# A change to a kernel

A Trainium2 kernel in raw Bass. Each change is traced through the code before it is run; then its result is given, and at the end why.

## The inputs

From the reference program:

~~~python
kernel_name = 'mk_decoder_preln_d1_seqx_r4_98bcc9'
~~~

The reference program's inputs, by name, type and shape:

~~~text
x: float32 [1, 2048, 256]
ctx_1024: float32 [1, 1601, 256]
L0_attn_Wq: float32 [256, 256]
L0_attn_Wk: float32 [256, 256]
L0_attn_Wv: float32 [256, 256]
L0_attn_Wo: float32 [256, 256]
L0_attn_Wg1: float32 [256, 16]
L0_attn_Wg2: float32 [16, 256]
L0_attn_norm_w: float32 [256]
L0_xattn_W_q: float32 [256, 256]
L0_xattn_b_q: float32 [256]
L0_xattn_W_k: float32 [256, 256]
L0_xattn_b_k: float32 [256]
L0_xattn_W_v: float32 [256, 256]
L0_xattn_b_v: float32 [256]
L0_xattn_W_o: float32 [256, 256]
L0_xattn_b_o: float32 [256]
L0_ffn_keys: float32 [16, 256]
L0_ffn_w1: float32 [16, 1024, 256]
L0_ffn_b1: float32 [16, 1024]
L0_ffn_w2: float32 [16, 256, 1024]
L0_ffn_b2: float32 [16, 256]
L0_ffn_rw: float32 [16, 256]
L0_ffn_rb: float32 [16]
~~~

## The kernel

This version passes the check below. Parts that the changes do not touch are left out, as marked.

~~~python
from contextlib import ExitStack
import numpy as np
import concourse.bass as bass
from concourse import mybir
ALU = mybir.AluOpType
ACT = mybir.ActivationFunctionType
F32 = mybir.dt.float32
BF16 = mybir.dt.bfloat16
U32 = mybir.dt.uint32
I32 = mybir.dt.int32
AX_X = mybir.AxisListType.X
P = 128
N = 2048
D = 256
KD = D // P
H = 16
HD = D // H
BLK = 512
NB = N // BLK
CH = 128
NC = BLK // CH
FT = 2 * D // P
HPT = H // FT
KEYS = 1601
KT = -(-KEYS // P)
KEYP = KT * P
KPART = KEYP // 4
EXP = 16
TOPK = 4
F = 1024
# ... lines 31 to 61 left out
def decoder_layer(nc, d):
    with ExitStack() as ctx:
        def sb(name, shape, dt=F32):
            return ctx.enter_context(nc.sbuf_tensor(name, shape, dt))
        def sem(name):
            return ctx.enter_context(nc.semaphore(name))
        psum = ctx.enter_context(nc.psum_tensor("psum", [P, 8, BLK], F32))
        x_t = sb("x_t", [P, KD, N])
        const = sb("const", [P, 6, P])
        mean_w, ident, causal = const[:, 0, :], const[:, 1, :], const[:, 2, :]
        own_state, expert_no, head_rows, half_rows = const[:, 3, 0:64], const[:, 3, 64:64 + EXP], const[:, 3, 96:96 + HPT], const[:, 4, 0:2]
        eps_ln = sb("eps_ln", [P, 1])
        eps_rms = sb("eps_rms", [P, 1])
        ones = sb("ones", [P, BLK])
        cent = sb("cent", [P, KD, BLK])
        sq = sb("sq", [P, KD, BLK])
        lnv = sb("lnv", [P, BLK])
        rstd = sb("rstd", [P, BLK])
        xn = sb("xn", [P, KD, BLK])
# ... lines 81 to 83 left out
        x_wo = sb("x_wo", [P, KD, D])
        x_wq = sb("x_wq", [P, KD, D])
        x_bq = sb("x_bq", [P, KD])
        x_bo = sb("x_bo", [P, KD])
# ... lines 88 to 94 left out
        n_dram = nc.dram_tensor("minus_ones", (P * BLK // 2,), BF16, kind="Internal").ap()
        k_dram = nc.dram_tensor("k_parts", (3, D, KEYP), BF16, kind="Internal").ap()
        Q_PART, K_PART = (0, 0, 1, 1, 0, 2), (0, 1, 0, 1, 2, 0)
        NPR = len(Q_PART)
        SHIFT = NPR * HD
        assert SHIFT == 96
        kps, kk_in, kp0, kr0, kp1, kp2, k_out, k_sqd, k_lps, k_lmax, k_neg, ld_wk = (sem("k_" + n) for n in (
            "kps", "kk_in", "kp0", "kr0", "kp1", "kp2", "out", "sqd", "lps", "lmax", "neg", "ld_wk"))
        a_sems = []
        with ExitStack() as st, nc.Block() as block:
# ... lines 105 to 148 left out
            s_mean = sema("mean"); s_cent = sema("cent"); s_sq = sema("sq"); s_var = sema("var")
            s_lnv = sema("lnv"); s_rstd = sema("rstd"); s_xn = sema("xn")
# ... lines 151 to 186 left out
            def _(pool):
# ... lines 188 to 191 left out
                def padded_values(i):
                    for u in range(2):
                        pool.wait_ge(s_vpl, 2 * i + u + 1)
                        src = v_pl[:, 2 * u:2 * u + 2, 0:D].rearrange("p c (h e d) -> p c h e d", e=2, d=HD)
# ... lines 196 to 223 left out
            def _(act):
# ... lines 225 to 289 left out
                def context_keys(i):
                    for t in range(KD):
# ... lines 292 to 294 left out
                        act.activation(kk[:, t, i * KPART:(i + 1) * KPART], psum[:, 5 + t, 0:KPART], ACT.Identity,
                                       bias=x_bk[:, t:t + 1]).then_inc(kk_in, 1)
# ... lines 297 to 336 left out
            def _(dve):
                def centred(b):
                    dve.wait_ge(s_mean, b + 1)
                    dve.tensor_tensor(cent[:], x_t[:, :, b * BLK:(b + 1) * BLK], psum[:, 3:4, :].to_broadcast([P, KD, BLK]),
                                      ALU.subtract).then_inc(s_cent, 1)
                def normalised(b):
                    dve.wait_ge(s_rstd, b + 1)
                    dve.wait_ge(s_cent, b + 1)
                    dve.tensor_tensor(xa[:, b % 2], cent[:], rstd[:].unsqueeze(1).to_broadcast([P, KD, BLK]), ALU.mult).then_inc(s_xn, 1)
# ... lines 346 to 495 left out
            def _(pe):
                def mean(b):
                    for k in range(KD):
                        mm = pe.matmul(psum[:, 3, :], mean_w, x_t[:, k, b * BLK:(b + 1) * BLK], start=k == 0, stop=k == KD - 1)
                    mm.then_inc(s_mean, 1)
                def variance(b):
                    pe.wait_ge(s_sq, b + 1)
                    for k in range(KD):
                        mm = pe.matmul(psum[:, 4, :], mean_w, sq[:, k, :], start=k == 0, stop=k == KD - 1)
                    mm.then_inc(s_var, 1)
# ... lines 506 to 673 left out
        k_op = arena[:].bitcast(BF16).rearrange("p (h n) -> p h n", h=H)
# ... lines 675 to 677 left out
        q_dram = nc.dram_tensor("q_parts", (3, D, N), BF16, kind="Internal").ap()
        m_dram = nc.dram_tensor("shifts", (NB, H, BLK), BF16, kind="Internal").ap()
        s_qop = [sem("b_qop_%d" % g) for g in range(4)]
# ... lines 681 to 685 left out
        def load_query_shifts(sp, i, g, landed):
            heads = slice(4 * g, 4 * g + 4)
            sp.dma_start(q_op[SHIFT:SHIFT + 1, heads], m_dram[bass.ds(i, 1), heads]).then_inc(landed, 16)
        MAX_BOUND = 40.0
        exact = sb("exact", [1, 1], I32)
        with ExitStack() as st, nc.Block() as block:
            def sbk(name, shape, dt=F32):
                return st.enter_context(nc.sbuf_tensor(name, shape, dt))
            x_bv = sbk("x_bv", [P, D])
# ... lines 695 to 701 stand in the diff
            b_all = sbk("b_all", [H, 1])
            b_low = sbk("b_low", [H, 1])
# ... lines 704 to 733 stand in the diff
            @block.scalar
            def _(act):
                def squares(b):
                    act.wait_ge(s_cent, b + 1)
                    if b > 0:
                        act.wait_ge(s_var, b)
                    act.activation(sq[:], cent[:], ACT.Square).then_inc(s_sq, 1)
# ... lines 741 to 747 left out
                def queries(b):
                    for t in range(KD):
# ... lines 750 to 752 left out
                        act.activation(qq[:, t, :], psum[:, 2 + t, :], ACT.Identity, bias=q_bias[:, t:t + 1],
                                       scale=float(HD) ** -0.5).then_inc(s_qq, 1)
                    act.wait_ge(s_qq, KD * b + KD)
                    if b > 0:
                        act.wait_ge(s_qlp, b)
                    act.activation(q_sq[:], qq[:], ACT.Square).then_inc(s_qsq, 1)
                def shifts(b):
                    act.wait_ge(s_btop, b + 1)
# ... lines 761 to 766 stand in the diff
                for b in range(NB):
# ... lines 768 to 775 left out
            def _(dve):
                def centred(b):
                    dve.wait_ge(s_mean, b + 1)
                    dve.tensor_tensor(cent[:], x_t[:, :, b * BLK:(b + 1) * BLK], psum[:, 0:1, :].to_broadcast([P, KD, BLK]),
                                      ALU.subtract).then_inc(s_cent, 1)
                def normalised(b):
                    dve.wait_ge(s_rstd, b + 1)
                    dve.wait_ge(s_cent, b + 1)
                    if b > 0:
                        dve.wait_ge(s_qps, KD * b)
# ... lines 786 to 802 stand in the diff
                    dve.wait_ge(s_qlen, b + 1)
                    dve.tensor_reduce(b_top[:, b:b + 1], q_len[:, b, :], AX_X, ALU.max).then_inc(s_btop, 1)
                def values(kt):
                    rows = min(P, KEYS - kt * P)
                    dve.wait_ge(vps, kt + 1)
                    for e in range(2):
                        dve.tensor_tensor(v_pad[0:rows, kt].rearrange("p (u e j) d -> p u e j d", u=2, e=2)[:, :, e, :, HD * e:HD * e + HD],
                                          psum[0:rows, 4 + kt % 2, 0:D].rearrange("p (u e j d) -> p u e j d", u=2, e=2, d=HD)[:, :, e],
# ... lines 811 to 843 left out
            def _(pe):
                def mean(b):
                    if b > 0:
                        pe.wait_ge(s_lnv, b)
                    for k in range(KD):
                        mm = pe.matmul(psum[:, 0, :], mean_w, x_t[:, k, b * BLK:(b + 1) * BLK], start=k == 0, stop=k == KD - 1)
                    mm.then_inc(s_mean, 1)
                def variance(b):
                    pe.wait_ge(s_sq, b + 1)
                    for k in range(KD):
                        mm = pe.matmul(psum[:, 0, :], mean_w, sq[:, k, :], start=k == 0, stop=k == KD - 1)
                    mm.then_inc(s_var, 1)
# ... lines 856 to 870 left out
                def values(kt):
                    rows = min(P, KEYS - kt * P)
# ... lines 873 to 881 left out
                for b in range(NB):
                    variance(b)
# ... lines 884 to 886 left out
                    if b + 1 < NB:
                        mean(b + 1)
                    lengths(b)
# ... lines 890 to 895 stand in the diff
            mx_t = st.enter_context(nc.sbuf_tensor("mx_t", [H, BLK], BF16))
            x_q, x_ms, x_mx, x_mt, x_mn, x_out = (sem("x_" + n) for n in ("q", "ms", "mx", "mt", "mn", "out"))
# ... lines 898 to 903 stand in the diff
                            sp.dma_start(q_all[r * HD:(r + 1) * HD], q_dram[n].rearrange("(h j) n -> j h n", j=HD)[:, :, bass.ds(i * BLK, BLK)]).then_inc(x_q, 16)
                        sp.wait_ge(x_mn, i + 1)
                        sp.dma_start(m_dram[bass.ds(i, 1)].rearrange("o h n -> (o h) n"), mx_t[:]).then_inc(x_out, 16)
# ... lines 907 to 918 left out
            def _(dve):
                with dve.If(dve.value_load(exact[0:1, 0:1], min_val=0, max_val=1)):
                    with dve.Fori(0, NB) as i:
                        turned = dve.to_reg(i)
# ... lines 923 to 961 left out
        with ExitStack() as st:
            def sbb(name, shape, dt=F32):
                return st.enter_context(nc.sbuf_tensor(name, shape, dt))
# ... lines 965 to 967 left out
            on = sbb("on", [P, KD, BLK])
            sums_row = [[HD] * 32, [0] * 32]
            GR = KT * 4
            s_sc, s_ex, s_pv, s_os, s_dn, s_rd, s_odd, s_on, s_wps, s_x2 = (sem("b_" + n) for n in (
                "sc", "ex", "pv", "os", "dn", "rd", "odd", "on", "wps", "x2"))
            rconst = sbb("rconst", [P, NC * EXP + EXP + TILES + TT + 1])
            seg = rconst[:, 0:NC * EXP]
            region = rconst[:, NC * EXP:NC * EXP + EXP]
            tile_no = rconst[:, NC * EXP + EXP:NC * EXP + EXP + TILES]
            tok_no = rconst[:, NC * EXP + EXP + TILES:]
# ... lines 978 to 989 stand in the diff
            lg = sbb("lg", [P, NC, EXP])
            top = sbb("top", [P, NC, 8])
            tix = sbb("tix", [P, NC, 8], U32)
            tif = sbb("tif", [P, NC, TOPK])
            wx = sbb("wx", [P, NC, TOPK])
            wsum = sbb("wsum", [P, NC])
            oh = sbb("oh", [P, NC, TOPK, EXP])
            pick = sbb("pick", [P, NC, TOPK, EXP])
            chosen = sbb("chosen", [P, EXP, NC])
            upto = sbb("upto", [P, EXP, NC])
            base = sbb("base", [P, EXP])
            pos = sbb("pos", [P, EXP, NC])
            slot = sbb("slot", [P, NC, TOPK])
            slot_i = sbb("slot_i", [P, NC, TOPK], I32)
            slot_t = sbb("slot_t", [P, NC, TOPK])
            entry = sbb("entry", [P, NC, TOPK, 2])
            need_i = sbb("need_i", [P, EXP], I32)
            need = sbb("need", [P, EXP])
            ends = sbb("ends", [P, EXP])
# ... lines 1009 to 1021 stand in the diff
            w1 = arena[:, 0:2 * W1].rearrange("p (a n) -> p a n", a=2)
# ... lines 1023 to 1029 left out
            idx = sbb("idx", [P, 8], U32)
            yb = sbb("yb", [P, D])
# ... lines 1032 to 1034 left out
            l_xg = [seme("ld_xg_%d" % n) for n in range(4)]
            s_idx = seme("idx"); s_xt = seme("xt"); s_xgt = seme("xgt"); s_hp = seme("hp"); s_hid = seme("hid"); s_yp = seme("yp")
# ... lines 1037 to 1050 stand in the diff
                with sp.Fori(0, NB - 1) as i:
                    for g in range(4):
                        sp.wait_ge(s_sc, 2 * GR * i + 2 * KT * (g + 1))
                        load_query_parts(sp, i + 1, g)
                        load_query_shifts(sp, i + 1, g, s_qop[g])
                def expert(t):
                    return sp.value_load(e_int[0:1, bass.ds(t, 1)], min_val=0, max_val=EXP - 1)
# ... lines 1058 to 1092 left out
                sp.dma_start(d["out"].rearrange("o n c -> (o n) c"), y_rows[0:N]).then_inc(out_done, 16)
                sp.wait_ge(out_done, 16)
# ... lines 1095 to 1121 stand in the diff
                                                    in_=entry[:, c, k, :], in_offset=None).then_inc(s_scat, 16)
                pool.wait_ge(s_zout, 32)
                pool.wait_ge(s_yout, 16 * NB)
                pool.wait_ge(s_xout, 16 * NB)
                def gather(t, a):
                    at = pool.value_load(place[0:1, bass.ds(t, 1)], min_val=0, max_val=2 * SPAN - 2)
                    pool.tensor_copy(idx[:, a:a + 1], slots[:, bass.ds(at, 1)].bitcast(U32)).then_inc(s_idx, 1)
# ... lines 1129 to 1133 left out
                def add(t, a):
# ... lines 1135 to 1144 left out
                with pool.Fori(0, TILES // 8) as i:
                    for a in range(8):
# ... lines 1147 to 1149 left out
                        add(t, a)
                for t in range(TILES // 8 * 8, TILES):
                    if t + G < TILES:
                        pool.wait_ge(s_xt, t + 1)
                        gather(t + G, (t + G) % 8)
# ... lines 1155 to 1165 stand in the diff
                def steps(i, first):
                    for n in range(GR):
                        for e in range(2):
# ... lines 1169 to 1171 left out
                            if step >= 3:
                                act.wait_ge(s_pv, step - 2)
# ... lines 1174 to 1187 stand in the diff
                        act.wait_ge(s_hp, 2 * t + b + 1)
                        for f in range(FF // 2 * b, FF // 2 * (b + 1)):
                            act.activation(hid[:, a, f, :], psum[:, 2 * a + b, (f % 4) * P:(f % 4 + 1) * P], ACT.Gelu,
                                           bias=w1[:, a, KD * F + f:KD * F + f + 1]).then_inc(s_hid, 1)
                act.preload_act_table_set("gelu_and_others")
                with act.Fori(0, TILES // 2) as i:
# ... lines 1194 to 1198 left out
            def _(dve):
# ... lines 1200 to 1202 left out
                def heads(i, g):
# ... lines 1204 to 1210 left out
                    if g % 2 == 0:
                        dve.scalar_tensor_tensor(out=on[:, g // 2, :], in0=osb[:, 0, :], scalar=half_rows[:, 0:1], in1=rden[:],
                                                 op0=ALU.mult, op1=ALU.mult).then_inc(s_on, 1)
                    else:
                        dve.scalar_tensor_tensor(out=rden[:], in0=osb[:, 1, :], scalar=half_rows[:, 1:2], in1=rden[:],
                                                 op0=ALU.mult, op1=ALU.mult).then_inc(s_odd, 1)
                        dve.wait_ge(s_odd, 2 * i + g // 2 + 1)
                        dve.wait_ge(s_on, 4 * i + g)
                        dve.tensor_tensor(on[:, g // 2, :], on[:, g // 2, :], rden[:], ALU.add).then_inc(s_on, 1)
# ... lines 1220 to 1252 stand in the diff
                    for c in range(NC):
                        dve.max(top[:, c, :], lg[:, c, :]).then_inc(s_top, 1)
                    ordered = dve.to_reg(2 * NC * j + NC)
                    dve.wait_ge(ld_const, 16)
                    dve.wait_ge(s_top, ordered)
                    for c in range(NC):
                        dve.max_index(tix[:, c, :], top[:, c, :], lg[:, c, :]).then_inc(s_top, 1)
                def choice(j):
                    dve.tensor_tensor(wx[:], top[:, :, 0:TOPK], top[:, :, 0:1].to_broadcast([P, NC, TOPK]), ALU.subtract).then_inc(s_gap, 1)
                    dve.wait_ge(s_top, 2 * NC * j + 2 * NC)
                    dve.tensor_copy(tif[:], tix[:, :, 0:TOPK]).then_inc(s_oh, 1)
                    dve.wait_ge(s_oh, 3 * j + 1)
                    dve.tensor_tensor(oh[:].rearrange("p t j e -> p (t j) e"),
                                      tif[:].rearrange("p t j -> p (t j)").unsqueeze(2).to_broadcast([P, NC * TOPK, EXP]),
                                      expert_no.unsqueeze(1).to_broadcast([P, NC * TOPK, EXP]), ALU.is_equal).then_inc(s_oh, 1)
                    dve.wait_ge(s_oh, 3 * j + 2)
                    dve.tensor_reduce(chosen[:], oh[:].rearrange("p t j e -> p e t j"), AX_X, ALU.add).then_inc(s_oh, 1)
                def entries(j):
                    dve.wait_ge(s_scat, 16 * NC * TOPK * j)
                    dve.tensor_copy(entry[:, :, :, 0:1].bitcast(U32),
                                    tok_no[:, bass.ds(j * NC, NC)].unsqueeze(2).unsqueeze(3).to_broadcast([P, NC, TOPK, 1])).then_inc(s_entry, 1)
                    dve.wait_ge(s_exp, j + 1)
                    dve.tensor_reduce(wsum[:], wx[:], AX_X, ALU.add).then_inc(s_wsum, 1)
                    dve.wait_ge(s_wsum, 2 * j + 1)
                    dve.reciprocal(wsum[:], wsum[:]).then_inc(s_wsum, 1)
                    dve.wait_ge(s_wsum, 2 * j + 2)
# ... lines 1279 to 1287 stand in the diff
                    dve.tensor_tensor(pos[:], pos[:], within, ALU.add).then_inc(s_within, 1)
                    dve.wait_ge(s_within, 5 * j + 3)
                    dve.tensor_tensor(pos[:], pos[:], base[:].unsqueeze(2).to_broadcast([P, EXP, NC]), ALU.add).then_inc(s_within, 1)
                    dve.wait_ge(s_within, 5 * j + 4)
                    dve.tensor_tensor(base[:], base[:], upto[:, :, NC - 1], ALU.add).then_inc(s_within, 1)
                    dve.tensor_tensor(pick[:], oh[:], pos[:].rearrange("p e t -> p t e").unsqueeze(2).to_broadcast([P, NC, TOPK, EXP]),
                                      ALU.mult).then_inc(s_slot, 1)
# ... lines 1295 to 1298 left out
                    dve.wait_ge(s_slot, 7 * j + 3)
                    dve.tensor_scalar(slot_i[:], slot_i[:], 7, None, ALU.arith_shift_right).then_inc(s_slot, 1)
                    dve.wait_ge(s_slot, 7 * j + 4)
                    dve.tensor_scalar(slot_t[:], slot_i[:], float(1 - P * SPAN), None, ALU.mult).then_inc(s_slot, 1)
                    dve.wait_ge(s_slot, 7 * j + 5)
                    dve.scalar_tensor_tensor(out=slot_t[:], in0=slot[:], scalar=float(SPAN), in1=slot_t[:], op0=ALU.mult, op1=ALU.add).then_inc(s_slot, 1)
                    dve.wait_ge(s_slot, 7 * j + 6)
# ... lines 1306 to 1326 stand in the diff
                    sums(i, 3)
                    heads(i, 3)
# ... lines 1329 to 1351 stand in the diff
                dve.wait_ge(s_within, 5 * NB)
                dve.tensor_tensor(need[:], base[:], region, ALU.subtract).then_inc(s_etile, 1)
                dve.wait_ge(s_etile, 1)
                dve.tensor_scalar(need[:], need[:], float(P - 1), None, ALU.add).then_inc(s_etile, 1)
                dve.wait_ge(s_etile, 2)
                dve.tensor_copy(need_i[:], need[:]).then_inc(s_etile, 1)
                dve.wait_ge(s_etile, 3)
# ... lines 1359 to 1411 left out
            def _(pe):
                def scores(i, n):
                    g, kt = divmod(n, KT)
                    rows = min(P, KEYS - kt * P)
# ... lines 1416 to 1428 left out
                def weighted(i, n):
                    g, kt = divmod(n, KT)
                    rows = min(P, KEYS - kt * P)
# ... lines 1432 to 1434 left out
                    for j in range(4):
                        mm = pe.matmul(psum[32 * j:32 * j + 32, 6, :], v_pad[0:rows, kt, 4 * g + j, :], pr[0:rows, (GR * i + n) % 3, j, :],
                                       start=kt == 0, stop=kt == KT - 1)
                    mm.then_inc(s_pv, 1)
                def output(i, t):
                    pe.wait_ge(s_on, 4 * i + 4)
                    if t > 0:
                        pe.wait_ge(s_x2, KD * i + t)
# ... lines 1443 to 1499 stand in the diff
                        g, kt = divmod(n, KT)
                        scores(i, n)
                        if n > 0:
                            weighted(i, n - 1)
                        elif not first:
                            weighted(i - 1, GR - 1)
                        if first and n == 5:
                            key_lengths()
                        if first:
                            continue
                        j = i - 1
                        if n == 6:
# ... lines 1512 to 1532 stand in the diff
                for i in range(1, NB):
                    steps(i, False)
# ... lines 1535 to 1546 stand in the diff
                    s, rnd = (t % G, t // G + 1) if s is None else (s, rnd)
                    pe.wait_ge(l_xg[s], 16 * rnd)
                    for k in range(KD):
                        mm = pe.transpose(psum[:, 6 + s % 2, k * P:(k + 1) * P], xg[:, s, k * P:(k + 1) * P], ident)
                    mm.then_inc(s_xt, 1)
                def first(t, a, rnd):
# ... lines 1553 to 1560 left out
                def second(t, a, rnd):
                    pe.wait_ge(l_w2[a], 16 * rnd + 16)
                    pe.wait_ge(s_hid, FF * (t + 1))
                    for f in range(FF):
                        mm = pe.matmul(psum[:, 4 + a, 0:D], hid[:, a, f, :], w2[:, a, f, :], start=f == 0, stop=f == FF - 1)
# ... lines 1566 to 1571 stand in the diff
                with pe.Fori(0, LAST // G) as i:
                    for a in range(G):
                        t = G * i + a
                        pe.wait_ge(s_hid, FF * t)
                        first(t + 1, (a + 1) % 2, 2 * i + 1 + (a + 1) // 2)
# ... lines 1577 to 1585 left out
def layouts(i):
    rope, const = constants()
    def rows(w):
# ... lines 1589 to 1625 left out
~~~

## The check

Each version is built for the chip and then run in the instruction-level simulator with its race detector on. The run must end, and the outputs must be finite and agree with the reference within bounds. A version can fail by a data race, a semaphore race, a deadlock, NaN or inf, wrong values, a read of memory that it has not written, or a refusal by the build. The simulator fills memory that was never written with NaN and refuses most reads of bytes that still belong to an earlier tile.

## Change 1, to the kernel above

~~~diff
--- before.py
+++ after.py
@@ -695,7 +695,7 @@
             q_bias = sbk("q_bias", [P, KD])
             qq = sbk("qq", [P, KD, BLK])
             q_sq = sbk("q_sq", [P, KD, BLK])
-            qp = sbk("qp", [P, 3, KD, BLK], BF16)
+            qp = sbk("qp", [P, 2, 3, KD, BLK], BF16)
             q_len = sbk("q_len", [H, NB, BLK])
             shift = sbk("shift", [H, NB, BLK], BF16)
             b_top = sbk("b_top", [H, NB])
@@ -704,30 +704,30 @@
             k_row, vps, v_in, v_set, ld_bv = (sem("k_" + n) for n in ("row", "vps", "v_in", "v_set", "ld_bv"))
             s_mean, s_cent, s_sq, s_var, s_lnv, s_rstd, s_xn = (sem("q_" + n) for n in ("mean", "cent", "sq", "var", "lnv", "rstd", "xn"))
             s_bias, s_qps, s_qq, s_qp0, s_qr0, s_qp1, s_qp2 = (sem("q_" + n) for n in ("bias", "qps", "qq", "qp0", "qr0", "qp1", "qp2"))
-            s_qsq, s_qlp, s_qlen, s_btop, s_lnb, s_shift, s_bmax, s_few, s_flag, s_qout, s_mout = (sem("q_" + n) for n in (
-                "qsq", "qlp", "qlen", "btop", "lnb", "shift", "bmax", "few", "flag", "qout", "mout"))
+            s_qsq, s_qlp, s_qlen, s_btop, s_lnb, s_shift, s_bmax, s_few, s_flag, s_mout = (sem("q_" + n) for n in (
+                "qsq", "qlp", "qlen", "btop", "lnb", "shift", "bmax", "few", "flag", "mout"))
+            s_qout = [sem("q_qout_%d" % n) for n in range(2)]
+            def load_key_parts(engine, r):
+                engine.dma_start(k_op[r * HD:(r + 1) * HD], k_dram[K_PART[r]].rearrange("(h j) n -> j h n", j=HD)[:, :, 0:KEYS]).then_inc(k_row, 16)
             @block.sync
             def _(sp):
                 sp.dma_start(x_bv[:], d["x_bv"].partition_broadcast(P)).then_inc(ld_bv, 16)
                 sp.wait_ge(k_out, 16 + 16 * 3 * NB)
-                for r, n in enumerate(K_PART):
-                    sp.dma_start(k_op[r * HD:(r + 1) * HD], k_dram[n].rearrange("(h j) n -> j h n", j=HD)[:, :, 0:KEYS]).then_inc(k_row, 16)
-                sp.dma_start(k_op[SHIFT:SHIFT + 1], n_dram[0:H * KEYS].rearrange("(o h n) -> o h n", o=1, h=H)).then_inc(k_row, 16)
+                for r in (0, 1, 2):
+                    load_key_parts(sp, r)
                 for b in range(NB):
                     sp.wait_ge(s_qp1, b + 1)
                     sp.wait_ge(s_qp2, b + 1)
                     for n in range(3):
-                        sp.dma_start(q_dram[n].rearrange("(t p) n -> p t n", p=P)[:, :, b * BLK:(b + 1) * BLK], qp[:, n]).then_inc(s_qout, 16)
+                        sp.dma_start(q_dram[n].rearrange("(t p) n -> p t n", p=P)[:, :, b * BLK:(b + 1) * BLK], qp[:, b % 2, n]).then_inc(s_qout[b % 2], 16)
                     sp.wait_ge(s_shift, b + 1)
                     sp.dma_start(m_dram[b], shift[:, b, :]).then_inc(s_mout, 16)
-                    if b == 2:
-                        sp.wait_ge(s_qout, 16 * 3 * 3)
-                        sp.wait_ge(s_mout, 16 * 3)
+                    if b == 1:
+                        sp.wait_ge(s_qout[0], 16 * 3)
+                        sp.wait_ge(s_mout, 16 * 2)
                         for g in range(4):
                             load_query_parts(sp, 0, g)
                             load_query_shifts(sp, 0, g, s_qop[g])
-                sp.wait_ge(s_mout, 16 * NB)
-                sp.wait_ge(s_qout, 16 * 3 * NB)
             @block.gpsimd
             def _(pool):
                 pool.memset(v_pad[:], 1.0).then_inc(v_set, 1)
@@ -761,6 +761,10 @@
                     act.activation(q_len[:, b, :], q_len[:, b, :], ACT.Ln).then_inc(s_lnb, 1)
                     act.wait_ge(s_lnb, b + 1)
                     act.activation(shift[:, b, :], q_len[:, b, :], ACT.Exp, scale=0.5).then_inc(s_shift, 1)
+                act.wait_ge(k_out, 16 + 16 * 3 * NB)
+                for r in (3, 4, 5):
+                    load_key_parts(act, r)
+                act.dma_start(k_op[SHIFT:SHIFT + 1], n_dram[0:H * KEYS].rearrange("(o h n) -> o h n", o=1, h=H)).then_inc(k_row, 16)
                 act.wait_ge(s_bias, 1)
                 squares(0)
                 deviations(0)
@@ -786,17 +790,17 @@
                     dve.tensor_tensor(xn[:], cent[:], rstd[:].unsqueeze(1).to_broadcast([P, KD, BLK]), ALU.mult).then_inc(s_xn, 1)
                 def first_parts(b):
                     dve.wait_ge(s_qq, KD * b + KD)
-                    if b > 0:
-                        dve.wait_ge(s_qout, 48 * b)
-                    dve.tensor_copy(qp[:, 0], qq[:]).then_inc(s_qp0, 1)
+                    if b > 1:
+                        dve.wait_ge(s_qout[b % 2], 48 * (b // 2))
+                    dve.tensor_copy(qp[:, b % 2, 0], qq[:]).then_inc(s_qp0, 1)
                     dve.wait_ge(s_qp0, b + 1)
                     dve.wait_ge(s_qsq, b + 1)
-                    dve.tensor_tensor(qq[:], qq[:], qp[:, 0], ALU.subtract).then_inc(s_qr0, 1)
+                    dve.tensor_tensor(qq[:], qq[:], qp[:, b % 2, 0], ALU.subtract).then_inc(s_qr0, 1)
                 def other_parts(b):
                     dve.wait_ge(s_qr0, b + 1)
-                    dve.tensor_copy(qp[:, 1], qq[:]).then_inc(s_qp1, 1)
+                    dve.tensor_copy(qp[:, b % 2, 1], qq[:]).then_inc(s_qp1, 1)
                     dve.wait_ge(s_qp1, b + 1)
-                    dve.tensor_tensor(qp[:, 2], qq[:], qp[:, 1], ALU.subtract).then_inc(s_qp2, 1)
+                    dve.tensor_tensor(qp[:, b % 2, 2], qq[:], qp[:, b % 2, 1], ALU.subtract).then_inc(s_qp2, 1)
                 def bounds(b):
                     dve.wait_ge(s_qlp, b + 1)
                     dve.tensor_scalar(q_len[:, b, :], psum[0:H, 6, :], k_len[:, 0:1], 1e-12, ALU.mult, ALU.add).then_inc(s_qlen, 1)
@@ -890,6 +894,10 @@
                     values(3 * b + 3)
                 pe.wait_ge(s_bmax, 2)
                 pe.matmul(psum[0:1, 7, 0:1], b_low[:], ones[0:H, 0:1], start=True, stop=True).then_inc(s_few, 1)
+        def queries_out(engine):
+            engine.wait_ge(s_qout[0], 16 * 3 * (NB // 2))
+            engine.wait_ge(s_qout[1], 16 * 3 * (NB // 2))
+            engine.wait_ge(s_mout, 16 * NB)
         with ExitStack() as st, nc.Block() as block:
             q_all = st.enter_context(nc.sbuf_tensor("q_all", [P, H, BLK], BF16))
             mx = st.enter_context(nc.sbuf_tensor("mx", [P, NC, H], F32))
@@ -898,6 +906,9 @@
             @block.sync
             def _(sp):
                 with sp.If(sp.value_load(exact[0:1, 0:1], min_val=0, max_val=1)):
+                    queries_out(sp)
+                    for g in range(4):
+                        sp.wait_ge(s_qop[g], 16 * (NPR + 1))
                     with sp.Fori(0, NB) as i:
                         sp.wait_ge(x_ms, H * NC * i)
                         for r, n in enumerate(Q_PART):
@@ -978,12 +989,17 @@
             keys = sbb("keys", [P, KD, EXP])
             rw = sbb("rw", [P, KD, EXP])
             rt = sbb("rt", [P, KD, EXP])
+            rtc = sbb("rtc", [P, KD, EXP])
+            bn = sbb("bn", [P, NC, 6])
+            mv = sbb("mv", [P, NC, 2])
+            ln4 = sbb("ln4", [P, NC])
+            rs4 = sbb("rs4", [P, NC])
+            nsq = sbb("nsq", [P, NC])
+            lgc = sbb("lgc", [P, NC, EXP])
             ksq = sbb("ksq", [P, KD, EXP])
             rb = sbb("rb", [P, EXP])
             cst = sbb("cst", [P, EXP])
-            neg = sbb("neg", [P, EXP])
             room = ctx_t[:].rearrange("p k n -> p (k n)")
-            x2b = room[:, 0:KD * BLK].rearrange("p (k n) -> p k n", k=KD)
             x2r = room[:, KD * BLK:KD * BLK + NC * D].rearrange("p (t n) -> p t n", t=NC)
             xr = room[:, KD * BLK + NC * D:KD * BLK + 2 * NC * D].rearrange("p (t n) -> p t n", t=NC)
             pad = room[:, KD * BLK + NC * D:KD * BLK + NC * D + 2 * SPAN].rearrange("p (t c) -> p t c", c=2)
@@ -1009,13 +1025,13 @@
             jump = sbb("jump", [P, TILES])
             cmp_e = pr[:, 0].rearrange("p j n -> p (j n)")[:, 0:TILES * EXP].rearrange("p (t e) -> p t e", e=EXP)
             l_r, s_set, s_pad, s_zout, s_cps, s_pre = (sem("r_" + n) for n in ("ld", "set", "pad", "zout", "cps", "pre"))
-            s_mean, s_cent, s_sq, s_var, s_lnv, s_rstd, s_xn, s_xsq, s_lps, s_lg = (sem("r_" + n) for n in (
-                "mean", "cent", "sq", "var", "lnv", "rstd", "xn", "xsq", "lps", "lg"))
-            s_x2b, s_x2p, s_x2r, s_yout, s_xtp, s_xr, s_xout = (sem("r_" + n) for n in ("x2b", "x2p", "x2r", "yout", "xtp", "xr", "xout"))
+            s_bn, s_ag, s_lnv, s_rstd, s_nsq, s_lps, s_lgc, s_lg = (sem("r_" + n) for n in (
+                "bn", "ag", "lnv", "rstd", "nsq", "lps", "lgc", "lg"))
+            s_x2p, s_x2r, s_yout, s_xr, s_xout = (sem("r_" + n) for n in ("x2p", "x2r", "yout", "xr", "xout"))
             s_entry = sem("r_entry")
             nc.clear_and_free_semaphores(a_sems)
-            s_top, s_gap, s_exp, s_oh, s_wsum, s_cnt, s_within, s_slot, s_scat, s_etile, s_pair = (sem("r_" + n) for n in (
-                "top", "gap", "exp", "oh", "wsum", "cnt", "within", "slot", "scat", "etile", "pair"))
+            s_top, s_gap, s_exp, s_oh, s_wsum, s_cnt, s_within, s_slot, s_scat, s_etile = (sem("r_" + n) for n in (
+                "top", "gap", "exp", "oh", "wsum", "cnt", "within", "slot", "scat", "etile"))
             def seme(name):
                 return sem("e_" + name)
             W1, W2 = KD * F + FF, FF * D
@@ -1037,14 +1053,17 @@
             s_yb = seme("yb"); s_y = seme("y"); s_add = seme("add")
             G = 4
             LAST = TILES - 1
+            def own_bank(j, n):
+                return n if j == NB - 1 else 7
             block = st.enter_context(nc.Block())
             @block.sync
             def _(sp):
+                queries_out(sp)
                 sp.dma_start(keys[:], d["f_keys"]).then_inc(l_r, 16)
                 sp.dma_start(rw[:], d["f_rw"]).then_inc(l_r, 16)
                 sp.dma_start(rb[:], d["f_rb"].partition_broadcast(P)).then_inc(l_r, 16)
                 sp.dma_start(rconst[:], d["rconst"]).then_inc(l_r, 16)
-                sp.wait_ge(s_set, 4)
+                sp.wait_ge(s_set, 3)
                 sp.dma_start(slot_rows.rearrange("(p t) c -> p t c", p=P), pad).then_inc(s_pad, 16)
                 sp.dma_start(xn_rows[N:N + P], x2r[:, 0]).then_inc(s_zout, 16)
                 sp.dma_start(y_rows[N:N + P], x2r[:, 1]).then_inc(s_zout, 16)
@@ -1095,27 +1114,18 @@
             @block.gpsimd
             def _(pool):
                 pool.wait_ge(s_pad, 16)
-                with pool.Fori(0, NB) as j:
-                    rows = bass.ds(j * BLK, BLK)
-                    pool.wait_ge(s_x2, KD * j + KD)
-                    pool.tensor_copy(x2b, x_t[:, :, rows]).then_inc(s_x2b, 1)
-                    pool.wait_ge(s_cent, j + 1)
-                    pool.tensor_tensor(sq[:], cent[:], cent[:], ALU.mult).then_inc(s_pair, 1)
-                    pool.wait_ge(s_pair, 2 * j + 1)
-                    pool.tensor_tensor(sq[:, 0, :], sq[:, 0, :], sq[:, 1, :], ALU.add).then_inc(s_sq, 1)
+                for j in range(NB):
+                    rows = slice(j * BLK, (j + 1) * BLK)
                     pool.wait_ge(s_x2r, 2 * j + 2)
                     pool.dma_start(y_rows[rows].rearrange("(t p) c -> p t c", p=P), x2r).then_inc(s_yout, 16)
-                    pool.wait_ge(s_xn, j + 1)
-                    pool.tensor_tensor(sq[:], xn[:], xn[:], ALU.mult).then_inc(s_pair, 1)
-                    pool.wait_ge(s_pair, 2 * j + 2)
-                    pool.tensor_tensor(sq[:, 0, :], sq[:, 0, :], sq[:, 1, :], ALU.add).then_inc(s_xsq, 1)
-                    turned = pool.to_reg(2 * j + 2)
-                    pool.wait_ge(s_pad, 16)
-                    pool.wait_ge(s_xr, turned)
+                    pool.wait_ge(s_rstd, j + 1)
+                    if j > 0:
+                        pool.wait_ge(s_xout, 16 * j)
+                    for c in range(NC):
+                        pool.tensor_scalar(xr[:, c], x2r[:, c], mv[:, c, 0:1], rs4[:, c:c + 1], ALU.subtract, ALU.mult).then_inc(s_xr, 1)
+                    pool.wait_ge(s_xr, NC * j + NC)
                     pool.dma_start(xn_rows[rows].rearrange("(t p) c -> p t c", p=P), xr).then_inc(s_xout, 16)
-                    placed = pool.to_reg(7 * j + 7)
-                    pool.wait_ge(s_pad, 16)
-                    pool.wait_ge(s_slot, placed)
+                    pool.wait_ge(s_slot, 7 * j + 7)
                     for c in range(NC):
                         for k in range(TOPK):
                             pool.indirect_dma_start(out=slot_rows, out_offset=bass.IndirectOffsetOnAxis(ap=slot_i[:, c, k:k + 1].bitcast(U32), axis=0),
@@ -1155,11 +1165,17 @@
                     add(t, t % 8)
             @block.scalar
             def _(act):
+                def last_rows(u):
+                    if u == 0:
+                        act.wait_ge(s_yout, 16 * (NB - 1))
+                        act.wait_ge(s_xr, NC * (NB - 1))
+                    act.wait_ge(s_bn, NC * (NB - 1) + 2 * u + 2)
+                    act.activation(x2r[:, 2 * u:2 * u + 2], psum[:, 2 + u, :].rearrange("p (t n) -> p t n", t=2), ACT.Copy).then_inc(s_x2r, 1)
                 def deviations(j):
-                    act.wait_ge(s_var, j + 1)
-                    act.activation(lnv[:], psum[:, 7, :], ACT.Ln, bias=eps_ln[:, 0:1]).then_inc(s_lnv, 1)
+                    act.wait_ge(s_ag, NC * j + NC)
+                    act.activation(ln4[:], mv[:, :, 1], ACT.Ln, bias=eps_ln[:, 0:1]).then_inc(s_lnv, 1)
                     act.wait_ge(s_lnv, j + 1)
-                    act.activation(rstd[:], lnv[:], ACT.Exp, scale=-0.5).then_inc(s_rstd, 1)
+                    act.activation(rs4[:], ln4[:], ACT.Exp, scale=-0.5).then_inc(s_rstd, 1)
                 def weights(j):
                     act.wait_ge(s_gap, j + 1)
                     act.activation(wx[:], wx[:], ACT.Exp).then_inc(s_exp, 1)
@@ -1174,14 +1190,17 @@
                             rows = min(P, KEYS - (n % KT) * P)
                             b = 2 * (p % 3)
                             act.activation(pr[0:rows, step % 3, 2 * e:2 * e + 2, :], psum[0:rows, b:b + 2, :], ACT.Exp).then_inc(s_ex, 1)
-                        if n == 21 and not first:
+                        if n == 25 and not first:
                             deviations(i - 1)
-                        if n == 43 and not first:
+                        if n == 35 and not first:
                             weights(i - 1)
+                queries_out(act)
                 steps(0, True)
                 for i in range(1, NB):
                     steps(i, False)
+                last_rows(0)
                 deviations(NB - 1)
+                last_rows(1)
                 weights(NB - 1)
                 def hidden(t, a):
                     for b in range(2):
@@ -1220,33 +1239,40 @@
                 def residual(i):
                     for t in range(KD):
                         dve.wait_ge(s_wps, KD * i + t + 1)
-                        dve.scalar_tensor_tensor(out=x_t[:, t, bass.ds(i * BLK, BLK)], in0=psum[:, 7, :], scalar=x_bo[:, t:t + 1],
+                        dve.scalar_tensor_tensor(out=x_t[:, t, bass.ds(i * BLK, BLK)], in0=psum[:, own_bank(i, t), :], scalar=x_bo[:, t:t + 1],
                                                  in1=x_t[:, t, bass.ds(i * BLK, BLK)], op0=ALU.add, op1=ALU.add).then_inc(s_x2, 1)
-                def centred(j):
-                    dve.wait_ge(s_mean, j + 1)
-                    dve.wait_ge(s_x2, KD * j + KD)
-                    dve.tensor_tensor(cent[:], x_t[:, :, bass.ds(j * BLK, BLK)], psum[:, 7:8, :].to_broadcast([P, KD, BLK]),
-                                      ALU.subtract).then_inc(s_cent, 1)
+                def statistics(j, u, rows):
+                    for c in range(2):
+                        dve.bn_stats(bn[:, 2 * u + c, :], rows[:, c]).then_inc(s_bn, 1)
+                    for c in range(2):
+                        dve.wait_ge(s_bn, NC * j + 2 * u + c + 1)
+                        dve.bn_aggr(mv[:, 2 * u + c, :], bn[:, 2 * u + c, :]).then_inc(s_ag, 1)
                 def residual_rows(j):
                     dve.wait_ge(s_zout, 32)
-                    dve.wait_ge(s_yout, 16 * j)
+                    if j > 0:
+                        dve.wait_ge(s_yout, 16 * j)
+                        dve.wait_ge(s_xr, NC * j)
                     for u in range(2):
                         dve.wait_ge(s_x2p, 2 * j + u + 1)
-                        dve.tensor_copy(x2r[:, 2 * u:2 * u + 2], psum[:, 7, :].rearrange("p (t n) -> p t n", t=2)).then_inc(s_x2r, 1)
-                def normalised(j):
+                        rows = psum[:, own_bank(j, 2 + u), :].rearrange("p (t n) -> p t n", t=2)
+                        if j < NB - 1:
+                            dve.tensor_copy(x2r[:, 2 * u:2 * u + 2], rows).then_inc(s_x2r, 1)
+                            dve.wait_ge(s_x2r, 2 * j + u + 1)
+                            rows = x2r[:, 2 * u:2 * u + 2]
+                        statistics(j, u, rows)
+                def best(j):
                     dve.wait_ge(s_rstd, j + 1)
-                    dve.wait_ge(s_lps, j)
-                    dve.tensor_tensor(xn[:], cent[:], rstd[:].unsqueeze(1).to_broadcast([P, KD, BLK]), ALU.mult).then_inc(s_xn, 1)
-                def normalised_rows(j):
-                    dve.wait_ge(s_pad, 16)
-                    dve.wait_ge(s_xout, 16 * j)
-                    for u in range(2):
-                        dve.wait_ge(s_xtp, 2 * j + u + 1)
-                        dve.tensor_copy(xr[:, 2 * u:2 * u + 2], psum[:, 7, :].rearrange("p (t n) -> p t n", t=2)).then_inc(s_xr, 1)
-                def best(j):
+                    dve.tensor_tensor(nsq[:], mv[:, :, 1], rs4[:], ALU.mult).then_inc(s_nsq, 1)
                     dve.wait_ge(s_lps, j + 1)
-                    dve.tensor_tensor(lg[:], psum[:, 7, 0:NC * EXP].rearrange("p (t e) -> p t e", t=NC),
-                                      cst[:].unsqueeze(1).to_broadcast([P, NC, EXP]), ALU.add).then_inc(s_lg, 1)
+                    dve.tensor_tensor(lg[:], psum[:, own_bank(j, 4), 0:NC * EXP].rearrange("p (t e) -> p t e", t=NC),
+                                      rs4[:].unsqueeze(2).to_broadcast([P, NC, EXP]), ALU.mult).then_inc(s_lgc, 1)
+                    dve.wait_ge(s_nsq, 2 * j + 1)
+                    dve.scalar_tensor_tensor(out=nsq[:], in0=nsq[:], scalar=float(D), in1=rs4[:], op0=ALU.mult, op1=ALU.mult).then_inc(s_nsq, 1)
+                    dve.wait_ge(s_nsq, 2 * j + 2)
+                    dve.tensor_tensor(lgc[:], cst[:].unsqueeze(1).to_broadcast([P, NC, EXP]), nsq[:].unsqueeze(2).to_broadcast([P, NC, EXP]),
+                                      ALU.subtract).then_inc(s_lgc, 1)
+                    dve.wait_ge(s_lgc, 2 * j + 2)
+                    dve.tensor_tensor(lg[:], lg[:], lgc[:], ALU.add).then_inc(s_lg, 1)
                     summed = dve.to_reg(j + 1)
                     dve.wait_ge(ld_const, 16)
                     dve.wait_ge(s_lg, summed)
@@ -1279,9 +1305,9 @@
                     dve.tensor_tensor(entry[:, :, :, 1:2].rearrange("p t j o -> p t (j o)"), wx[:], wsum[:].unsqueeze(2).to_broadcast([P, NC, TOPK]),
                                       ALU.mult).then_inc(s_entry, 1)
                     dve.wait_ge(s_cnt, j + 1)
-                    total = psum[:, 7, 0:EXP * NC].rearrange("p (e t) -> p e t", e=EXP)
-                    within = psum[:, 7, EXP * NC:2 * EXP * NC].rearrange("p (e t) -> p e t", e=EXP)
-                    dve.tensor_tensor_scan(upto[:].rearrange("p e t -> p (e t)"), seg, psum[:, 7, 0:EXP * NC], 0.0, ALU.mult, ALU.add).then_inc(s_within, 1)
+                    total = psum[:, own_bank(j, 5), 0:EXP * NC].rearrange("p (e t) -> p e t", e=EXP)
+                    within = psum[:, own_bank(j, 5), EXP * NC:2 * EXP * NC].rearrange("p (e t) -> p e t", e=EXP)
+                    dve.tensor_tensor_scan(upto[:].rearrange("p e t -> p (e t)"), seg, psum[:, own_bank(j, 5), 0:EXP * NC], 0.0, ALU.mult, ALU.add).then_inc(s_within, 1)
                     dve.wait_ge(s_within, 5 * j + 1)
                     dve.tensor_tensor(pos[:], upto[:], total, ALU.subtract).then_inc(s_within, 1)
                     dve.wait_ge(s_within, 5 * j + 2)
@@ -1306,21 +1332,16 @@
                     dve.wait_ge(s_entry, 2 * j + 3)
                     dve.tensor_copy(slot_i[:], slot_t[:]).then_inc(s_slot, 1)
                 def steps(i, first):
-                    if not first:
-                        centred(i - 1)
                     sums(i, 0)
                     heads(i, 0)
                     if not first:
-                        normalised(i - 1)
                         residual_rows(i - 1)
                     sums(i, 1)
                     heads(i, 1)
                     if not first:
-                        normalised_rows(i - 1)
                         best(i - 1)
+                        choice(i - 1)
                     sums(i, 2)
-                    if not first:
-                        choice(i - 1)
                     heads(i, 2)
                     if not first:
                         entries(i - 1)
@@ -1329,23 +1350,20 @@
                     residual(i)
                 dve.memset(pad, 0.0).then_inc(s_set, 1)
                 dve.memset(x2r[:, 0:2], 0.0).then_inc(s_set, 1)
-                dve.memset(neg[:], -1.0).then_inc(s_set, 1)
                 dve.wait_ge(l_r, 16 * 4)
-                dve.wait_ge(s_set, 3)
+                dve.wait_ge(s_set, 2)
                 dve.tensor_copy(pad[:, :, 0:1].bitcast(U32), tok_no[:, TT:TT + 1].unsqueeze(1).to_broadcast([P, SPAN, 1])).then_inc(s_set, 1)
                 dve.tensor_copy(base[:], region).then_inc(s_entry, 1)
                 dve.tensor_tensor(ksq[:], keys[:], keys[:], ALU.mult).then_inc(s_pre, 1)
                 dve.scalar_tensor_tensor(out=rt[:], in0=keys[:], scalar=2.0, in1=rw[:], op0=ALU.mult, op1=ALU.add).then_inc(s_pre, 1)
                 dve.wait_ge(s_cps, 1)
                 dve.tensor_tensor(cst[:], rb[:], psum[:, 7, 0:EXP], ALU.subtract).then_inc(s_pre, 1)
-                dve.wait_ge(s_pre, 3)
+                dve.tensor_tensor(rtc[:], rt[:], psum[:, 7, EXP:2 * EXP].unsqueeze(1).to_broadcast([P, KD, EXP]), ALU.subtract).then_inc(s_pre, 1)
+                dve.wait_ge(s_pre, 4)
                 steps(0, True)
                 for i in range(1, NB):
                     steps(i, False)
-                centred(NB - 1)
                 residual_rows(NB - 1)
-                normalised(NB - 1)
-                normalised_rows(NB - 1)
                 best(NB - 1)
                 choice(NB - 1)
                 entries(NB - 1)
@@ -1443,57 +1461,39 @@
                     elif i > 0:
                         pe.wait_ge(s_within, 5 * i)
                     else:
-                        pe.wait_ge(s_pre, 3)
+                        pe.wait_ge(s_pre, 4)
                     for u in range(KD):
-                        mm = pe.matmul(psum[:, 7, :], x_wo[:, u, t * P:(t + 1) * P], on[:, u, :], start=u == 0, stop=u == KD - 1)
+                        mm = pe.matmul(psum[:, own_bank(i, t), :], x_wo[:, u, t * P:(t + 1) * P], on[:, u, :], start=u == 0, stop=u == KD - 1)
                     mm.then_inc(s_wps, 1)
-                def mean(j):
+                def residual_turned(j, u):
                     pe.wait_ge(s_x2, KD * j + KD)
-                    for k in range(KD):
-                        mm = pe.matmul(psum[:, 7, :], mean_w, x_t[:, k, bass.ds(j * BLK, BLK)], start=k == 0, stop=k == KD - 1)
-                    mm.then_inc(s_mean, 1)
-                def variance(j, reader, read):
-                    pe.wait_ge(reader, read)
-                    pe.wait_ge(s_sq, j + 1)
-                    pe.matmul(psum[:, 7, :], mean_w, sq[:, 0, :], start=True, stop=True).then_inc(s_var, 1)
-                def turned(j, u, src, done):
+                    if u > 0 and j < NB - 1:
+                        pe.wait_ge(s_x2r, 2 * j + 1)
                     for c in range(2):
                         for k in range(KD):
-                            mm = pe.transpose(psum[:, 7, c * D + k * P:c * D + (k + 1) * P],
-                                              src[:, k, (2 * u + c) * P:(2 * u + c + 1) * P], ident)
-                    mm.then_inc(done, 1)
-                def residual_turned(j, u, reader=s_lnv):
-                    pe.wait_ge(s_x2b, j + 1)
-                    if u == 0:
-                        pe.wait_ge(reader, j + 1)
-                    else:
-                        pe.wait_ge(s_x2r, 2 * j + 1)
-                    turned(j, u, x2b, s_x2p)
-                def normalised_turned(j, u):
-                    pe.wait_ge(s_xn, j + 1)
-                    if u == 0:
+                            mm = pe.transpose(psum[:, own_bank(j, 2 + u), c * D + k * P:c * D + (k + 1) * P],
+                                              x_t[:, k, j * BLK + (2 * u + c) * P:j * BLK + (2 * u + c + 1) * P], ident)
+                    mm.then_inc(s_x2p, 1)
+                def logits(j):
+                    if j < NB - 1:
                         pe.wait_ge(s_x2r, 2 * j + 2)
-                    else:
-                        pe.wait_ge(s_xr, 2 * j + 1)
-                    turned(j, u, xn, s_xtp)
-                def logits(j):
-                    pe.wait_ge(s_xr, 2 * j + 2)
-                    pe.wait_ge(s_xsq, j + 1)
                     for c in range(NC):
                         for k in range(KD):
-                            pe.matmul(psum[:, 7, c * EXP:(c + 1) * EXP], xn[:, k, c * P:(c + 1) * P], rt[:, k, :], start=k == 0, stop=False)
-                        mm = pe.matmul(psum[:, 7, c * EXP:(c + 1) * EXP], sq[:, 0, c * P:(c + 1) * P], neg[:], start=False, stop=True)
+                            mm = pe.matmul(psum[:, own_bank(j, 4), c * EXP:(c + 1) * EXP], x_t[:, k, j * BLK + c * P:j * BLK + (c + 1) * P], rtc[:, k, :],
+                                           start=k == 0, stop=k == KD - 1)
                     mm.then_inc(s_lps, 1)
                 def counts(j):
                     pe.wait_ge(s_lg, j + 1)
                     pe.wait_ge(s_oh, 3 * j + 3)
                     picked = chosen[:].rearrange("p e t -> p (e t)")
-                    pe.matmul(psum[:, 7, 0:EXP * NC], ones[:, 0:P], picked, start=True, stop=True)
-                    pe.matmul(psum[:, 7, EXP * NC:2 * EXP * NC], causal, picked, start=True, stop=True).then_inc(s_cnt, 1)
+                    pe.matmul(psum[:, own_bank(j, 5), 0:EXP * NC], ones[:, 0:P], picked, start=True, stop=True)
+                    pe.matmul(psum[:, own_bank(j, 5), EXP * NC:2 * EXP * NC], causal, picked, start=True, stop=True).then_inc(s_cnt, 1)
                 def key_lengths():
                     pe.wait_ge(s_pre, 2)
                     for k in range(KD):
-                        mm = pe.matmul(psum[:, 7, 0:EXP], ones[:, 0:P], ksq[:, k, :], start=k == 0, stop=k == KD - 1)
+                        pe.matmul(psum[:, 7, 0:EXP], ones[:, 0:P], ksq[:, k, :], start=k == 0, stop=k == KD - 1)
+                    for k in range(KD):
+                        mm = pe.matmul(psum[:, 7, EXP:2 * EXP], mean_w, rt[:, k, :], start=k == 0, stop=k == KD - 1)
                     mm.then_inc(s_cps, 1)
                 def steps(i, first):
                     for n in range(GR):
@@ -1512,21 +1512,13 @@
                             output(j, 0)
                         elif n == 9:
                             output(j, 1)
-                        elif n == 12:
-                            mean(j)
+                        elif n == 18:
+                            residual_turned(j, 0)
                         elif n == 20:
-                            variance(j, s_cent, j + 1)
-                        elif n == 22:
-                            residual_turned(j, 0)
-                        elif n == 25:
                             residual_turned(j, 1)
-                        elif n == 33:
-                            normalised_turned(j, 0)
-                        elif n == 35:
-                            normalised_turned(j, 1)
+                        elif n == 23:
+                            logits(j)
                         elif n == 37:
-                            logits(j)
-                        elif n == 46:
                             counts(j)
                 pe.wait_ge(k_row, 16 * NPR + 16)
                 steps(0, True)
@@ -1535,12 +1527,8 @@
                 weighted(NB - 1, GR - 1)
                 output(NB - 1, 0)
                 output(NB - 1, 1)
-                mean(NB - 1)
-                residual_turned(NB - 1, 0, s_cent)
+                residual_turned(NB - 1, 0)
                 residual_turned(NB - 1, 1)
-                variance(NB - 1, s_x2r, 2 * NB)
-                normalised_turned(NB - 1, 0)
-                normalised_turned(NB - 1, 1)
                 logits(NB - 1)
                 counts(NB - 1)
                 def gathered(t, s=None, rnd=None):
@@ -1566,6 +1554,7 @@
                     mm.then_inc(s_yp, 1)
                     pe.wait_ge(s_y, t)
                 pe.wait_ge(s_within, 5 * NB)
+                pe.wait_ge(s_x2r, 2 * NB)
                 gathered(0)
                 first(0, 0, 1)
                 gathered(1)
~~~

### Trace

1. Hunks in order.
   - `qp` gains a slot dimension, and `s_qout` becomes two semaphores.
   - Key rows are split between the sync and scalar queues. The block 0 query load moves from `b == 2` to `b == 1`, and the tail waits leave the block.
   - `first_parts` and `other_parts` index `b % 2`.
   - `queries_out` is added, and is called in the exact branch and in the last block.
   - New buffers are `rtc, bn, mv, ln4, rs4, nsq, lgc`. `neg` and `x2b` go.
   - Router semaphores are renamed. `own_bank` gives the last block banks 0 to 5. `s_set` target becomes 3.
   - Pool: squares are removed, and `xr` is built by `tensor_scalar`.
   - Act: `last_rows`, small `deviations`, slots 25 and 35.
   - Dve: `statistics`, a new `best`, `choice` moved, and `rtc` computed.
   - Pe: means, variances and normalised transposes are removed; logits read `x_t`; slots become 18, 20, 23, 37; a final `s_x2r` wait is added.

2. `qp` slots. Block 2 waits `s_qout[0] >= 48*(2//2) = 48`, which is the three DMAs of block 0. Block 3 waits `s_qout[1] >= 48`. Can block 2's own DMAs fill that count? They are issued after `s_qp1`, `s_qp2 >= 3`, hence after the wait. At `b == 1` sync has issued only block 0 on `s_qout[0]` (48) and two shift rows (32), so both waits are full counts. `queries_out` needs 96, 96 and 64, and six, six and four DMAs give those.

3. Key rows. Both queues wait `k_out >= 208`, which also covers the `n_dram` fill. Partitions 0-47 come from sync, and 48-95 plus 96 from act. `k_row` ends at 7*16 = 112, the value `pe.wait_ge(k_row, 16 * NPR + 16)` wants. Act is delayed before `squares(0)`, but `k_out` counts DMAs of the earlier block, so no cycle forms. Whether `q_op` shares bytes with a buffer live at b=1 lies in omitted lines.

4. DMAs in flight past the block end. `qp` and `shift` are freed while being read. Who writes those bytes next? In the exact branch sync waits `queries_out` before filling `q_all`, and also for 112 on each `s_qop`, so `m_dram` is not rewritten under the early shift load. In the last block, sync and act both begin with `queries_out`. Dve first writes only `pad` and `x2r`, views of the older `ctx_t`, then waits `l_r >= 64`, whose DMAs follow sync's wait. Pool waits `s_pad`, which is downstream too. No printed writer gets ahead.

5. Setup. `s_set` receives pad memset, `x2r` memset and the U32 copy: 3, as sync expects. `key_lengths` closes its first group in bank 7 columns 0-15 before starting the group in 16-31. The Trainium skill on PSUM says `first_mm` clears bits, not data, so the first sums survive. Dve reads both after `s_cps`; `rtc` has one PSUM input. `s_pre` reaches 4: `ksq`, `rt`, `cst`, `rtc`. `output(0,0)` waits 4, before any logits.

6. Arithmetic. The old logit was xn·rt − |xn|² + cst. x·(rt − mean rt) equals (x − mean)·rt; times `rs4` it is xn·rt. `nsq` becomes var·rs, then ·256·rs, which is |xn|². `lgc = cst − nsq` and `lg` adds it. Values agree up to rounding.

7. Middle block, j=1 (step 2). `output` at n=6, 9 uses bank 7. `residual_turned(1,0)` waits `s_x2 >= 4`, so both bank reads are over. u=1 waits `s_x2r >= 3`, which is the copy of u=0; statistics then read `x2r`, not PSUM. `logits` waits 4. `counts` waits `s_lg >= 2`, after the logit read, which dve itself waited for through `s_lgc`. `output(2,0)` waits `s_within >= 10`. Bank 7 is serial throughout.

8. Reuse of `mv`, `rs4`, `x2r`. `residual_rows(1)` waits `s_yout >= 16` and `s_xr >= 4`; pool issues four `tensor_scalar` per block, so its reads of all three are complete. Act's read of `mv` ended before `s_rstd`, awaited in `best(0)`. Dve's reads of `rs4` are awaited through `s_nsq` and `s_lgc`. Each `bn_aggr` waits for its `bn_stats`: 4j+2u+c+1. Four `s_ag` increments per block match `NC * j + NC`. Act's rewrite of `rs4` follows `s_ag`, downstream of the pool wait.

9. Pool. `xr` overlaps `pad`, whose DMA is awaited by `s_pad`. Later blocks wait `s_xout >= 16*j`. `mv` and `rs4` scalars are `[P,1]` of one dtype in SBUF. The DMA waits `s_xr >= 4j+4`, so the writes have landed across the cores as the GPSIMD page of the Trainium skill requires.

10. Deadlock with the new slots? Act stops at n=25 for `s_ag`; dve needs `s_x2p` from pe n=20, which needs only earlier exponentials. Act stops at n=35 for `s_gap`; dve needs `heads(i,1)`, lps from n=23 and rstd from n=25. Which `weighted` matmul `heads(i,1)` needs is omitted, but the old pe at n=35 waited for `s_xr`, issued by dve after `heads(i,1)`, so that matmul comes no later than n=35. Act has issued exp 35 by then. Pe at 37 waits for `choice`, now before `sums(i,2)`, so it does not need weighted(38). `entries` waits `s_exp` from n=35 and `s_cnt` from 37. No cycle. Pool's scatter of j waits `s_slot`, and dve's next need of pool is one step later.

11. Last block. Are banks 0-5 free of scores? Last `weighted` must consume the last exponential (its wait is omitted), and `output` also waits `s_on >= 16`, which is downstream of all weighted sums. Output uses banks 0, 1; transposes 2, 3; logits 4; counts 5. Dve runs `bn_stats` on bank 2. Does act read it simultaneously? `last_rows(0)` waits `s_bn` 12+2 = 14, and u=1 waits 16; both are after dve's reads of that bank. Act also waits `s_yout` 48 and `s_xr` 12 before overwriting `x2r`.

12. `s_x2r` now has two incrementers: dve gives 1-6, act 7-8. Could a wait for 6 be met by act? Act's increment follows `s_bn` 14, which dve issued after waiting for its own 6. It is ordered. Before expert matmuls reuse banks, pe waits `s_within >= 20` (banks 4, 5) and `s_x2r >= 8` (banks 2, 3); banks 0, 1 ended with `s_x2` 8.

13. Legality: `bn_stats` takes 256 fp32 and writes 6 per row, and `bn_aggr` writes 2. The limit on row length is not in the Trainium skill; 256 is modest. Space grows 6 KiB in the query block and under 1 KiB in the last; totals cannot be formed. Omitted lines could still name a removed semaphore, but nothing printed does.

14. No printed fault survives. The riskiest new access is act's read of banks 2 and 3 beside dve's statistics, closed by `act.wait_ge(s_bn, NC * (NB - 1) + 2 * u + 2)`. Next is the reuse of `qp` bytes after its block, closed by `queries_out`. The forecast is a pass, with remaining doubt in aliasing in omitted lines.

Verdict before the run: it passes the check (chance of passing: 80 in 100).

### Result

The version failed with a semaphore race.

~~~text
SemaphoreRace: DVE (I-5568) increments semaphore 121:r_top from 0 to 1 but is not ordered after Pool (I-2928), which cleared it: on hardware the increment may land before that and be discarded.
~~~

## Trying a fix

DVE (I-5568) takes semaphore 121, `r_top`, from 0 to 1 with no order after Pool (I-2928), which cleared it. The clear comes from `nc.clear_and_free_semaphores(a_sems)`; `s_top` is created after it and likely reuses a freed number. Before the change, Pool incremented `s_x2b` for block 0, PE waited on it before the transposes, and DVE waited for those. The change removed that chain. For block 0, `residual_rows` skips its `s_xr` wait, so nothing from Pool reaches DVE before `dve.max`. With `s_top` and `s_gap` still created after the clear, the repair must order DVE after the clear, and ACT before it waits on `s_gap`. A late `s_xr` wait in `best` would leave ACT's wait uncovered. Moving the `x2r` memset to Pool orders DVE at `s_set`, then SP, PE and ACT through DVE.

~~~diff
--- before.py
+++ after.py
@@ -1114,4 +1114,5 @@
             @block.gpsimd
             def _(pool):
+                pool.memset(x2r[:, 0:2], 0.0).then_inc(s_set, 1)
                 pool.wait_ge(s_pad, 16)
                 for j in range(NB):
@@ -1350,5 +1351,4 @@
                     residual(i)
                 dve.memset(pad, 0.0).then_inc(s_set, 1)
-                dve.memset(x2r[:, 0:2], 0.0).then_inc(s_set, 1)
                 dve.wait_ge(l_r, 16 * 4)
                 dve.wait_ge(s_set, 2)
~~~

Pool increments `s_set` after its clear, and DVE cannot pass `dve.wait_ge(s_set, 2)` without it, so every `s_top` increment follows the clear. The count stays 3 for SP. The memset stands before Pool's `s_pad` wait, so no cycle forms, and DVE rewrites `x2r` only after `s_zout`. No space is added. A second fault hidden by the first, in the omitted lines or the new bank uses, is the main remaining doubt. Chance of passing: 80 in 100.

The patched version passed the check.

The run confirms that the added order removes the reported race and shows no second fault; the patched version was not run on a chip. The patch cures the fault: `dve.wait_ge(s_set, 2)` now needs an increment that Pool makes after its clear. It gives up only DVE's and SP's freedom to start that setup before Pool. No further printed place needs mending, since the later router semaphores are reached through DVE.

## Why change 1 failed

The deciding rule comes from the message: an increment not ordered after the clear of its semaphore may be discarded. The Trainium skill's architecture page adds that engines run in parallel and synchronize only through semaphores. Before the change, Pool's squares, through `s_sq` and `s_xsq`, protected these lines as well as `s_x2b`.

A late clear on a chip could lose a count and leave `dve.wait_ge(s_top, ordered)` stuck. DVE reaches `best(0)` only inside `steps(1, False)`, so Pool would have to lag through all of `steps(0, True)` and about half of the next step. Harm is possible but improbable; this was not run.

The trace in hindsight. Step 1 wrote "Router semaphores are renamed" and passed over the unchanged line between the edited ones, `nc.clear_and_free_semaphores(a_sems)`. No later step visited it. Nine router semaphores were removed and four added, and the removed `s_x2b`, `s_sq` and `s_xsq` carried Pool's only printed increments that another engine awaited before DVE first raised `s_top`.

Step 10 checked waits for cycles and noted that DVE needs Pool only one step later. It took that as harmless, though it is exactly the missing order. Step 12 tested one semaphore for competing increments, but no step asked whether an index was still being cleared. Step 14's "No printed fault survives" is therefore false.

The printed code showed it. `s_entry`, which DVE raises early in `dve.tensor_copy(base[:], region).then_inc(s_entry, 1)`, was created before the clear, while `s_top` was created after it. Following `best(0)` backwards through `s_lg`, `s_lps`, `s_rstd` and `s_x2p` meets no Pool increment. The patched version puts one at `s_set`, ahead of all of these.

To carry over. When a change removes an engine's increments or their waits, look for a semaphore clear on that engine, and trace the first increment of each semaphore created after it back to that engine. If no chain remains, the new semaphore may reuse an index whose clear is still pending.
